# A change to a kernel

A Trainium2 kernel in raw Bass. Each change is traced through the code before it is run; then its result is given, and at the end why.

## The inputs

From the reference program:

~~~python
kernel_name = 'mk_seq_preln_d1_jaxref_r8_34bab7'
~~~

The reference program's inputs, by name, type and shape:

~~~text
L0_attn_x: float32 [2, 2048, 128]
L0_attn_in_W: float32 [128, 128]
L0_attn_in_b: float32 [128]
L0_attn_log_dt: float32 [128]
L0_attn_C: float32 [128, 32, 2]
L0_attn_log_A_real: float32 [128, 32]
L0_attn_A_imag: float32 [128, 32]
L0_attn_D_skip: float32 [128]
L0_attn_glu_W: float32 [256, 128]
L0_attn_glu_b: float32 [256]
L0_attn_out_W: float32 [128, 128]
L0_attn_out_b: float32 [128]
L0_ffn_router_w: float32 [128, 14]
L0_ffn_rms_w: float32 [14, 128]
L0_ffn_w1: float32 [14, 128, 256]
L0_ffn_w2: float32 [14, 256, 128]
L0_ffn_rms_w_s: float32 [2, 128]
L0_ffn_w1_s: float32 [2, 128, 256]
L0_ffn_w2_s: float32 [2, 256, 128]
~~~

## The kernel

This version passes the check below. Parts that the changes do not touch are left out, as marked.

~~~python
from contextlib import ExitStack
import numpy as np
import concourse.bass as bass
from concourse import mybir
F32 = mybir.dt.float32
U32 = mybir.dt.uint32
ALU = mybir.AluOpType
ACT = mybir.ActivationFunctionType
AX = mybir.AxisListType
P = 128
LN_EPS = 1e-5
RMS_EPS = 1.1920929e-07
PI = float(np.pi)
MAGIC = 12582912.0
LOG2E = float(np.log2(np.e))
LN2_HI = 0.693359375
LN2_LO = float(np.log(2.0) - 0.693359375)
TWO_PI = 6.2831850
FACT = [1.0, 1.0, 2.0, 6.0, 24.0, 120.0, 720.0, 5040.0, 40320.0, 362880.0]
def build_kernel(nc, x, in_w, in_b, log_dt, c_par, log_a, a_imag, d_skip, glu_w, glu_b,
                 out_w, out_b, router_w, rms_w, w1, w2, rms_ws, w1s, w2s, out):
    B, L, D = x.shape
    N = a_imag.shape[1]
    NT = B * L // P
    NC = L // P
    NPAIR = D // 2
    NG, HG = 4, D // 4
    PG = HG // 2
    NX = D // 4
    E, ES, HID = w1.shape[0], w1s.shape[0], w1.shape[2]
    EA, HC = E + ES, HID // P
    TOKENS = B * L
    ROUTES = 2 * TOKENS
    STEP = 6
    NBLK = -(-(ROUTES // P + E - 1) // STEP) * STEP
    UNROLL = 2 * STEP
    LOOPS = (NBLK - STEP) // UNROLL
    LOADS = NBLK - STEP + UNROLL
    RB = TOKENS // P + 1
    NULL = E * RB
    NROW = (NULL + 1) * P
    ROW = D + 2
    NOWHERE = 1 << 20
# ... lines 44 to 55 stand in the diff
        def sb(name, shape, dt=F32):
            return ctx.enter_context(nc.sbuf_tensor(name, shape, dt))
        def sem(name):
            return ctx.enter_context(nc.semaphore(name))
        bank = [ctx.enter_context(nc.psum_tensor(f"bank{i}", [P, 512], F32)) for i in range(8)]
        x_sb = sb("x_sb", [P, NT, D])
        xn = sb("xn", [P, NT, D])
        xnT = sb("xnT", [P, 2, 512])
        u = sb("u", [P, D, NT])
        v1 = sb("v1", [P, D, 2, N])
        v2 = sb("v2", [P, NPAIR, P])
        area = sb("area", [P, 13312])
        v2_flat = v2[:].rearrange("p q s -> p (q s)")
        xn_flat = xn[:].rearrange("p i d -> p (i d)")
        abb = [a_.rearrange("p (h c) -> p h c", h=HG) for a_ in
               (area[:, 0:2048], area[:, 2048:4096], xn_flat[:, 0:2048], xn_flat[:, 2048:4096])]
        mag = area[:, 4096:8192].rearrange("p (g m) -> p g m", g=NG)
        trig = [t_.rearrange("p (r m) -> p r m", r=2) for t_ in
                (area[:, 8192:10240], area[:, 10240:12288], area[:, 0:2048], area[:, 2048:4096])]
        rnd = area[:, 12288:13312]
        s_bd = sb("s_bd", [P, NPAIR, 2, NT])
        st = sb("st", [P, 2, NX, NT])
        v1_flat = v1[:].rearrange("p h r n -> p (h r n)")
        hank = [h_.rearrange("p (h t) -> p h t", h=HG)
                for h_ in (area[:, 8192:12288], xn_flat, area[:, 0:4096], area[:, 4096:8192])]
        yq = area[:, 0:4096]
# ... lines 82 to 87 left out
        sg = v2_flat[:, 6144:7168].rearrange("p (z m) -> p z m", z=2)
        ga = v2_flat[:, 7168:8192].rearrange("p (z m) -> p z m", z=2)
        hx = area[:, 0:NT * 2 * ROW].rearrange("p (i k c) -> p i k c", i=NT, k=2)
        u_flat = u[:].rearrange("p h c -> p (h c)")
        lg, lgm, gt = [u_flat[:, 64 * i:64 * i + TILES * E].rearrange("p (i e) -> p i e", e=E) for i in range(3)]
        oh, sel = [u_flat[:, 192 + 128 * i:192 + 128 * i + 2 * TILES * E].rearrange("p (k i e) -> p k i e", k=2, e=E)
                   for i in range(2)]
        seen, upto, first = [u_flat[:, 448 + 128 * i:448 + 128 * i + (TILES + 1) * E].rearrange("p (e i) -> p e i", e=E)
                             for i in range(3)]
        best = u_flat[:, 896:896 + 8 * TILES].rearrange("p (i n) -> p i n", i=TILES)
        which = u_flat[:, 960:960 + 8 * TILES].bitcast(U32).rearrange("p (i n) -> p i n", i=TILES)
        x2T = u_flat[:, 2048:3072].rearrange("p (z m) -> p z m", z=2)
        w2h = u_flat[:, 3584:4096].rearrange("p (e d) -> p e d", e=ES * HC)
        ended = u_flat[:, 1024:1024 + E]
        cols = u_flat[:, 1056:1058]
# ... lines 103 to 109 stand in the diff
        yl = area[:, 0:8192].rearrange("p (k i d) -> p k i d", k=2, i=NT)
        ident = sb("ident", [P, P])
        exch = sb("exch", [P, P])
        srow = sb("srow", [P, 1])
        halfpi = sb("halfpi", [P, 1])
        zero = sb("zero", [P, 1])
        spare = sb("spare", [P, 1])
        inb_bc = sb("inb_bc", [P, D])
        outb_bc = sb("outb_bc", [P, D])
        glub = sb("glub", [P, 2])
        dskip = sb("dskip", [P, NG])
        wnat = v2[:, NPAIR - 4:NPAIR, :]
        wT = sb("wT", [P, 4, P])
        p33 = sb("p33", [P, N + 1])
        z33 = sb("z33", [P, N + 1])
# ... lines 125 to 149 left out
        stats = sb("stats", [P, NT, 6])
        mv = sb("mv", [P, NT, 2])
        ve = sb("ve", [P, NT])
        wsum = sb("wsum", [P, 1])
        rstdr = sb("rstdr", [P, NT])
        shift = sb("shift", [P, CH, 4])
        glubh = sb("glubh", [P, 1])
        rs0 = sb("rs0", [P, NT])
        rs1 = sb("rs1", [P, NT])
        rstd = sb("rstd", [P, NT])
        nmr = sb("nmr", [P, NT])
        rs2 = sb("rs2", [P, NT])
        rs1p = sb("rs1p", [P, NT])
        cbig_flat = cbig[:].rearrange("p q m -> p (q m)")
        upper, ones = cbig_flat[:, 0:P], cbig_flat[:, P:2 * P]
        iota_e, region = cbig_flat[:, 256:256 + E], cbig_flat[:, 272:272 + E]
        xinit = sb("xinit", [P, ROW])
# ... lines 167 to 173 stand in the diff
        gsum = sb("gsum", [P, TILES])
        e14 = [sb(f"e14_{i}", [P, E]) for i in range(4)]
        pos = area[:, 12824:12888].bitcast(U32).rearrange("p (k i) -> p k i", k=2)
        etab = sb("etab", [P, NBLK + STEP], U32)
# ... lines 178 to 185 stand in the diff
        kp_dram = nc.dram_tensor("kp_dram", [NG * P, 256], F32, kind="Internal")
        par_in = sem("par_in")
        x_in = [sem(f"x_in{g}") for g in range(4)]
        w_in = sem("w_in")
        b_in = sem("b_in")
        const_ready = sem("const_ready")
        pool_step = sem("pool_step")
        dve_step = sem("dve_step")
        act_step = sem("act_step")
        ab_ready = sem("ab_ready")
        ab_out = sem("ab_out")
        abb_in = [sem(f"abb_in{g}") for g in range(NG)]
        abb_used = sem("abb_used")
        turns_ready = sem("turns_ready")
        psin_ready = sem("psin_ready")
# ... lines 201 to 260 left out
        ids_ready = sem("ids_ready")
# ... lines 262 to 284 left out
        so_ps = sem("so_ps")
        so_added = sem("so_added")
        rows_out = sem("rows_out")
        xs_in = [sem(f"xs_in{z}") for z in range(UNROLL)]
# ... lines 289 to 296 left out
        yb_out = [sem(f"yb_out{z}") for z in range(STEP)]
        low_in = [sem(f"low_in{c}") for c in range(CH // 2)]
# ... lines 299 to 301 left out
        def in_bank(u_):
            if WOVEN <= u_ < SH_FIRST:
# ... lines 304 to 323 left out
        def _(sp):
# ... lines 325 to 328 left out
            def load_x(g):
                sp.dma_start(x_sb[:, 8 * g:8 * g + 8, :], x_tok[:, 8 * g:8 * g + 8, :]).then_inc(x_in[g], 16)
# ... lines 331 to 364 left out
            for e in range(0, SP_PADS, 4):
                _, ends = nc.values_load_multi_w_load_instructions(
                    ptab[0:1, e:min(e + 4, SP_PADS)], engines=[mybir.EngineType.SP], min_val=0, max_val=(NULL - 1) * P)
                for r in ends:
                    sp.dma_start(xs_dram.ap()[bass.ds(r, P), :], xinit[:]).then_inc(pads_out, 16)
            sp.wait_ge(btab_ready, 1)
            sp.wait_ge(pads_out, 16 * (E + 1))
            xs_rows = xs_dram.ap().rearrange("(b p) c -> p b c", p=P)
            def load_rows(first, z0, routed=None, n=4):
                _, places = nc.values_load_multi_w_load_instructions(
                    btab[0:1, bass.ds(first, n)], engines=[mybir.EngineType.SP], min_val=0, max_val=NULL)
                if routed is not None:
                    sp.wait_ge(rows_out, routed)
                for z, r in enumerate(places, z0):
                    sp.dma_start(xs[:, z, :], xs_rows[:, bass.ds(r, 1), :]
                                 .rearrange("p b c -> p (b c)")).then_inc(xs_in[z], 16)
            for z in range(0, UNROLL, 4):
# ... lines 382 to 388 stand in the diff
            with sp.Fori(0, LOOPS - 1) as it:
                for z in range(0, UNROLL, 4):
                    sp.wait_ge(yb_ready, it * UNROLL + (z + 4 + 2))
                    load_rows(it * UNROLL + (UNROLL + z), z)
            sp.wait_ge(yb_ready, (LOOPS - 1) * UNROLL + 4 + 2)
            load_rows(LOOPS * UNROLL, 0)
            sp.wait_ge(yb_ready, (LOOPS - 1) * UNROLL + 6 + 2)
            load_rows(LOOPS * UNROLL + 4, 4, n=2)
            for z in range(STEP, STEP + 4):
                sp.wait_ge(xs_in[z], 16 * LOOPS)
                sp.nop().then_inc(xs_in[z], 16)
            for z, r in enumerate(low):
                sp.wait_ge(yb_out[z], r)
            for c in range(CH // 2):
                rows = slice(8 * c, 8 * c + 8)
                sp.dma_start(yl[:, 0, rows], y_tok[:, 0, rows]).then_inc(low_in[c], 16)
            for z, r in enumerate(high):
                sp.wait_ge(yb_out[z], r)
            for c in range(CH):
                rows = slice(4 * c, 4 * c + 4)
                sp.dma_start(yl[:, 1, rows], y_tok[:, 1, rows]).then_inc(high_in[c], 16)
            out_tok = out.rearrange("b (c p) d -> p (b c) d", p=P)
            for c in range(CH):
                rows = slice(4 * c, 4 * c + 4)
                sp.wait_ge(sum_ready, c + 1)
                sp.dma_start(out_tok[:, rows], x_sb[:, rows]).then_inc(out_done, 16)
# ... lines 415 to 421 stand in the diff
            g_ = nc.gpsimd
            steps = [0]
            def link(ins):
                steps[0] += 1
                ins.then_inc(pool_step, 1)
                pool.wait_ge(pool_step, steps[0])
            link(g_.memset(ident[:], 0.0))
            link(g_.affine_select(out=ident[:], in_=ident[:], compare_op=ALU.not_equal, fill=1.0,
                                  base=0, pattern=[[-1, P]], channel_multiplier=1))
            link(g_.memset(exch[:], 0.0))
            link(g_.affine_select(out=exch[:], in_=exch[:], compare_op=ALU.not_equal, fill=1.0,
                                  base=-(P - 1), pattern=[[1, P]], channel_multiplier=1))
            link(g_.iota(srow[:], pattern=[[0, 1]], base=0, channel_multiplier=1,
                         allow_small_or_imprecise_dtypes=True))
            g_.memset(halfpi[:], PI / 2)
            link(g_.memset(zero[:], 0.0))
            g_.memset(dskip[:], 0.0).then_inc(dskip_zero, 1)
            link(g_.memset(xinit[:], 0.0))
            g_.memset(xinit[:, D:D + 1].bitcast(U32), NOWHERE).then_inc(xinit_ready, 1)
            link(g_.memset(cbig[:], 0.0))
            g_.engine_nop().then_inc(const_ready, 1)
            tt, ts = g_.tensor_tensor, g_.tensor_scalar
# ... lines 444 to 490 left out
            g_.engine_nop().then_inc(q_ready, 1)
            pool.wait_ge(u_ps, 8)
            g_.memset(ksb, 0.0).then_inc(ksb_zero, 1)
            pool.wait_ge(k_ps, NG)
            link(g_.memset(ones, 1.0))
            link(g_.affine_select(out=upper, in_=ones, compare_op=ALU.is_gt, fill=0.0,
                                  base=0, pattern=[[1, P]], channel_multiplier=-1))
            g_.iota(iota_e, pattern=[[1, E]], base=0, channel_multiplier=0, allow_small_or_imprecise_dtypes=True)
            g_.iota(region, pattern=[[RB * P, E]], base=0, channel_multiplier=0,
                    allow_small_or_imprecise_dtypes=True).then_inc(iota_ready, 1)
            pool.wait_ge(y_ps, 1)
            pool.wait_ge(b_in, 48)
            pool.wait_ge(x0_ready, 2)
            for g in range(4):
                rows = slice(8 * g, 8 * g + 8)
                g_.tensor_tensor(x_sb[:, rows], x_sb[:, rows], outb_bc[:].unsqueeze(1).broadcast_to([P, 8, D]),
# ... lines 507 to 513 stand in the diff
            g_.memset(first[:, :, 0:1], 0.0).then_inc(iota_ready, 1)
            pool.wait_ge(ids_ready, 1)
            for c in range(CH):
                pool.wait_ge(hx_ready, c + 1)
                pool.wait_ge(pos_ready, c + 1)
                for i in range(TILES * c, TILES * c + TILES):
                    for k in range(2):
                        pool.indirect_dma_start(out=xs_dram.ap(), out_offset=bass.IndirectOffsetOnAxis(ap=pos[:, k, i:i + 1], axis=0),
                                                in_=hx[:, i, k, :], in_offset=None, bounds_check=NROW - 1,
                                                oob_is_err=False).then_inc(rows_out, 16)
            last_row = pool.to_reg(ROUTES - 1)
# ... lines 525 to 531 stand in the diff
            with pool.Fori(0, LOOPS) as it:
# ... lines 533 to 539 stand in the diff
            steps = [0]
            def link(ins):
                steps[0] += 1
                ins.then_inc(dve_step, 1)
                dve.wait_ge(dve_step, steps[0])
            v.memset(s_bd[:], 0.0).then_inc(sbd_zero, 1)
            dve.wait_ge(w_in, 48)
            link(v.tensor_reduce(out=wsum[:], in_=wnat[:, 0, :], axis=AX.X, op=ALU.add))
            link(v.tensor_scalar(wsum[:], wsum[:], 1.0 / D, None, ALU.mult))
            v.tensor_scalar(wnat[:, 0, :], wnat[:, 0, :], wsum[:, 0:1], None, ALU.subtract).then_inc(centred, 1)
            dve.wait_ge(par_in, 64)
            link(v.tensor_scalar(p33[:], p33[:], -87.0, 88.0, ALU.max, ALU.min))
            link(v.tensor_scalar(z33[:], p33[:], LOG2E, MAGIC + 127.0, ALU.mult, ALU.add))
            link(v.tensor_scalar(q33[:], z33[:], -(MAGIC + 127.0), None, ALU.add))
            link(v.scalar_tensor_tensor(out=r33[:], in0=q33[:], scalar=-LN2_HI, in1=p33[:], op0=ALU.mult, op1=ALU.add))
            link(v.scalar_tensor_tensor(out=r33[:], in0=q33[:], scalar=-LN2_LO, in1=r33[:], op0=ALU.mult, op1=ALU.add))
# ... lines 556 to 559 left out
            link(v.tensor_scalar(z33[:].bitcast(U32), z33[:].bitcast(U32), 23, None, ALU.logical_shift_left))
# ... lines 561 to 565 left out
            link(v.tensor_scalar(fr[:, 1, :], ab[:, 1, :], float(P), None, ALU.mult))
            link(v.tensor_scalar(frq[:], fr[:], MAGIC, None, ALU.add))
            link(v.tensor_scalar(frq[:], frq[:], -MAGIC, None, ALU.add))
            link(v.tensor_tensor(fr[:], fr[:], frq[:], ALU.subtract))
            v.tensor_scalar(frq[:].bitcast(U32), fr[:].bitcast(U32), 0x7FFFFFFF, None, ALU.bitwise_and).then_inc(turns_ready, 1)
# ... lines 571 to 574 left out
            def ln_stats(g):
                dve.wait_ge(x_in[g], 16)
                for i in range(8 * g, 8 * g + 8):
                    last = v.bn_stats(stats[:, i, :], x_sb[:, i, :])
                link(last)
            def ln_scale():
# ... lines 581 to 586 left out
                link(v.scalar_tensor_tensor(out=y1, in0=y2, scalar=1.0 / D, in1=y1, op0=ALU.mult, op1=ALU.add))
                link(v.tensor_scalar(ve[:], y1, LN_EPS, None, ALU.add))
                link(v.tensor_scalar(y0.bitcast(U32), ve[:].bitcast(U32), -0.5, RSQRT_SEED, ALU.mult, ALU.add))
# ... lines 590 to 600 left out
            def reversed_roots():
                dve.wait_ge(rev_ps, 1)
                link(v.tensor_copy(rstdr[:], bank[0][:, 0:NT]))
            def table_args(g):
# ... lines 605 to 610 left out
                link(v.tensor_scalar(rv, f, srow[:, 0:1], MAGIC, ALU.mult, ALU.add))
                link(v.tensor_scalar(rnd, rnd, -MAGIC, None, ALU.add))
# ... lines 613 to 615 left out
                v.tensor_scalar(trig[g][:, 0].bitcast(U32), trig[g][:, 1].bitcast(U32), 0x7FFFFFFF, None,
# ... lines 617 to 656 left out
            def weigh_states(g):
                dve.wait_ge(b_ps, g + 1)
                x_ = slice(8 * g, 8 * g + 8)
                shape = [P, 2, 8, NT]
# ... lines 661 to 688 left out
            for i in range(25, NT):
                last = v.tensor_scalar(x_sb[:, i, :], x_sb[:, i, :], rs1p[:, i:i + 1], nmr[:, i:i + 1], ALU.mult, ALU.add)
# ... lines 691 to 701 left out
            def over_experts(a):
                return a.unsqueeze(2).broadcast_to([P, TILES, E])
            after, nb, cnb, wgt = [x_[:] for x_ in e14]
# ... lines 705 to 709 left out
            def chunk_step(c, r, unit):
                norm, routes = c < CH, 0 <= r < CH
                if norm:
                    k = slice(TILES * c, TILES * c + TILES)
                    src, y0, tmp, root = vars2[:, c], root0[:, c], roott[:, c], roots[:, c]
                if routes:
                    kr = slice(TILES * r, TILES * r + TILES)
                    dve.wait_ge(r_ps, r + 1)
                    v.tensor_tensor(lg, bank[1][:, 0:TILES * E].rearrange("p (i e) -> p i e", e=E),
                                    over_experts(roots[:, r, 1]), ALU.mult)
                    v.drain()
                    for i in range(TILES):
                        v.max(best[:, i, :], lg[:, i, :])
                if norm:
                    dve.wait_ge(o_ps, c + 1)
                    v.tensor_tensor(x_sb[:, k], bank[4][:].rearrange("p (i d) -> p i d", i=TILES), x_sb[:, k],
                                    ALU.add).then_inc(x2_ready, 1)
                v.drain()
                if routes:
# ... lines 729 to 732 left out
                    for i in range(TILES):
                        v.max_index(which[:, i, :], best[:, i, :], lg[:, i, :])
                if norm:
                    for i in range(TILES * c, TILES * c + TILES):
                        v.bn_stats(stats[:, i, :], x_sb[:, i, :])
# ... lines 738 to 740 left out
                if routes:
                    chosen = which[:, :, 0:2].rearrange("p i k -> p k i").unsqueeze(3).broadcast_to([P, 2, TILES, E])
                    v.tensor_tensor(oh, iota_e.unsqueeze(1).unsqueeze(1).broadcast_to([P, 2, TILES, E]), chosen, ALU.is_equal)
                if norm:
                    for i in range(TILES * c, TILES * c + TILES):
                        v.bn_aggr(mv[:, i, :], stats[:, i, :])
                v.drain()
                if routes:
                    v.tensor_tensor(seen[:, :, 1:TILES + 1].rearrange("p e i -> p i e"), oh[:, 0], oh[:, 1], ALU.add)
                if norm:
                    v.tensor_scalar(vars2[:, c, 1], mv[:, k, 1], LN_EPS, None, ALU.add)
                    v.tensor_scalar(vars2[:, c, 0], mv[:, k, 1], 1.0 + RMS_EPS, RMS_EPS * LN_EPS, ALU.mult, ALU.add)
                v.drain()
                if routes:
                    v.tensor_tensor_scan(upto.rearrange("p e i -> p (e i)"), first.rearrange("p e i -> p (e i)"),
                                         seen.rearrange("p e i -> p (e i)"), 0.0, ALU.mult, ALU.add)
                if norm:
                    v.tensor_scalar(y0.bitcast(U32), src.bitcast(U32), -0.5, RSQRT_SEED, ALU.mult, ALU.add)
# ... lines 759 to 765 stand in the diff
                    v.scalar_tensor_tensor(out=tmp, in0=src, scalar=-0.703952253, in1=y0, op0=ALU.mult, op1=ALU.mult)
                    v.drain()
                    v.tensor_tensor(tmp, tmp, y0, ALU.mult)
                    v.drain()
                    v.scalar_tensor_tensor(out=y0, in0=tmp, scalar=1.68191391, in1=y0, op0=ALU.add, op1=ALU.mult)
                if routes:
                    if not norm:
# ... lines 773 to 782 stand in the diff
                if r == CH - 1:
                    dve.wait_ge(count_ps, 1)
                    v.tensor_copy(after, bank[1][:, 0:E])
                v.drain()
                if r == CH - 1:
                    v.tensor_copy(ptab[0:1], after[0:1]).then_inc(ptab_ready, 1)
                if routes:
                    with nc.allow_low_precision(reason="the sums are whole numbers"):
                        v.tensor_reduce(pos[:, :, kr], sel, AX.X, ALU.add)
                    dve.wait_ge(ex_ready, r + 1)
                    v.tensor_reduce(total[:], gt, AX.X, ALU.add)
                if norm:
                    v.tensor_tensor(tmp, src, y0, ALU.mult)
                v.drain()
                if routes:
# ... lines 798 to 806 left out
                if routes:
                    v.reciprocal(hx[:, kr, 0, D + 1], gsum[:])
# ... lines 809 to 811 left out
                if routes:
                    v.tensor_tensor(hx[:, kr, 1, D + 1], hx[:, kr, 0, D + 1], e2[:], ALU.mult).then_inc(pos_ready, 1)
# ... lines 814 to 818 left out
            def add_looped(u_):
                dve.wait_ge(so_ps, u_ + 1)
                row = x_sb[:, bass.ds(u_, 1), :].rearrange("p i d -> p (i d)")
                v.tensor_tensor(row, bank[7][:, P:P + D], row, ALU.add).then_inc(so_added, 1)
            def add_group(u_, n):
                dve.wait_ge(so_ps, u_ + n)
                v.tensor_tensor(x_sb[:, u_:u_ + n], bank[out_bank(u_)][:, out_at(u_):out_at(u_) + P * n]
                                .rearrange("p (i d) -> p i d", i=n), x_sb[:, u_:u_ + n], ALU.add).then_inc(so_added, n)
            dve.wait_ge(rwm_ps, 1)
            v.scalar_tensor_tensor(out=rw[:], in0=bank[1][:, 0:E], scalar=-1.0 / D, in1=rw[:],
# ... lines 829 to 832 left out
            for i in range(CH + 1):
# ... lines 834 to 836 left out
                if 3 <= i < CH:
                    add_group(i - 3, 1)
# ... lines 839 to 843 left out
            v.tensor_scalar(nb, nb, MAGIC, None, ALU.add)
            v.drain()
            v.tensor_scalar(nb, nb, -MAGIC, None, ALU.add)
            v.drain()
            v.tensor_tensor_scan(cnb, ones[:, 0:E], nb, 0.0, ALU.mult, ALU.add)
            v.tensor_scalar(wgt, nb, -1.0, float(RB), ALU.mult, ALU.add)
            v.drain()
            v.tensor_scalar(wgt[:, E - 1:E], nb[:, E - 1:E], 0.0, float(2 * NULL), ALU.mult, ALU.add)
            v.tensor_scalar(ended, cnb, srow[:, 0:1], None, ALU.is_le)
            v.drain()
            v.tensor_reduce(cols[:, 0:1], ended[:, 0:E - 1], AX.X, ALU.add)
            v.tensor_tensor(nb, ended, wgt, ALU.mult)
            v.drain()
            v.tensor_reduce(cols[:, 1:2], nb, AX.X, ALU.add)
            v.drain()
            v.tensor_tensor(cols[:, 1:2], cols[:, 1:2], srow[:], ALU.add).then_inc(cols_ready, 1)
            dve.wait_ge(rows_ps, 1)
# ... lines 861 to 873 stand in the diff
            v.engine_nop().then_inc(yb_ready, 2)
            def fetch_weights(at, z):
                r = dve.value_load(etab[0:1, bass.ds(at, 1)], min_val=0, max_val=(E - 1) * HID)
                v.tensor_copy(wc[:, z % STEP], v1_flat.rearrange("p (w m) -> p w m", w=2)[:, :, bass.ds(r, HID)]).then_inc(wc_ready, 1)
            dve.wait_ge(w1_ready, CH)
            dve.wait_ge(ew2_in, 16 * 2 * HC)
            fetch_weights(0, 0)
            fetch_weights(1, 1)
            add_group(WOVEN - 3, 3)
# ... lines 883 to 913 stand in the diff
        def _(act):
            a = nc.scalar
            steps = [0]
            def link(ins):
                steps[0] += 1
                ins.then_inc(act_step, 1)
                act.wait_ge(act_step, steps[0])
            act.dma_start(wnat[:, 0, :], in_w).then_inc(w_in, 16)
            act.dma_start(wnat[:, 1:3, :], glu_w.rearrange("(c p) h -> p c h", p=P)).then_inc(w_in, 16)
            act.dma_start(wnat[:, 3, :], out_w).then_inc(w_in, 16)
            act.dma_start(inb_bc[:], in_b.partition_broadcast(P)).then_inc(b_in, 16)
            act.dma_start(outb_bc[:], out_b.partition_broadcast(P)).then_inc(b_in, 16)
            act.dma_start(glub[:], glu_b.rearrange("(c p) -> p c", p=P), allow_slow_non_contiguous=True).then_inc(b_in, 16)
            act.dma_start(rmsn[0:E, :], rms_w).then_inc(rms_in, 16)
            act.dma_start(rmsn[E:EA, :], rms_ws).then_inc(rms_in, 16)
# ... lines 929 to 950 left out
            a.activation(mag128[:], ab[:, 0, :], ACT.Exp, scale=float(P))
# ... lines 952 to 971 left out
            def add_norm(lo, hi):
                for i in range(lo, hi):
                    last = a.activation(x_sb[:, i, :], x_sb[:, i, :], ACT.Identity, bias=nmr[:, i:i + 1],
# ... lines 975 to 1036 left out
            def normalise(c):
                act.wait_ge(scale_ready, c + 1)
                k = slice(4 * c, 4 * c + 4)
                for i in range(4):
                    last = a.activation(hx[:, 4 * c + i, 0, 0:D], x_sb[:, 4 * c + i, :], ACT.Identity,
# ... lines 1042 to 1044 left out
                a.copy(hx[:, k, 1, 0:D], hx[:, k, 0, 0:D]).then_inc(hx_ready, 1)
# ... lines 1046 to 1053 left out
            def tanh_shared(u_):
                act.wait_ge(sh_ps, u_ + 1)
                if u_ >= 3:
                    act.wait_ge(so_ps, u_ - 2)
# ... lines 1058 to 1095 left out
            def silu_shared(u_, z):
                act.wait_ge(sh_ps, u_ + 1)
                a.activation(ysh[:, z % 2].rearrange("p e m -> p (e m)"), bank[6][:], ACT.Silu).then_inc(sh_ready, 1)
# ... lines 1099 to 1101 left out
            for u_ in range(WOVEN, SH_FIRST):
                act.wait_ge(sh_ps, u_ + 1)
                act.wait_ge(so_ps, u_ - 2)
                a.activation(half[u_ % 3].rearrange("p e m -> p (e m)"), bank[in_bank(u_)][:], ACT.Silu).then_inc(sh_ready, 1)
                e = SP_PADS + u_ - WOVEN
                if e < E:
                    if e == SP_PADS:
                        act.wait_ge(ptab_ready, 1)
                    r = act.value_load(ptab[0:1, e:e + 1], min_val=0, max_val=(NULL - 1) * P)
                    act.dma_start(xs_dram.ap()[bass.ds(r, P), :], xinit[:]).then_inc(pads_out, 16)
            a.nop().then_inc(xt_ready, 2)
            a.nop().then_inc(act_ready, 2)
            def copy_xsT(q, p):
                act.wait_ge(xt_ps, q + 1)
                act.wait_ge(hid_ps, q + 1)
                a.copy(xsT[:, p % 3], bank[p % 2][:, 0:2 * P]).then_inc(xt_ready, 1)
            def silu(q, p):
                act.wait_ge(hid_ps, q + 4)
                act.wait_ge(yb_ps, q + 1)
                a.activation(act_sb[:, p % 3], bank[2 + p % 2][:], ACT.Silu).then_inc(act_ready, 1)
            copy_xsT(0, 0)
            copy_xsT(1, 1)
            silu(0, 0)
# ... lines 1125 to 1137 stand in the diff
            pe.wait_ge(const_ready, 1)
            pe.wait_ge(w_in, 48)
            pe.wait_ge(centred, 1)
            for c in range(4):
                last = tr(bank[4][:, P * c:P * c + P], wnat[:, c, :], ident[:])
            last.then_inc(wT_ps, 1)
            def turn_x(i):
                if i % 2 == 0:
                    pe.wait_ge(x_in[i // 2], 16)
                if i >= 2:
                    pe.wait_ge(xnT_ready, i - 1)
                for c in range(4):
                    last = mm(bank[i % 2][:, P * c:P * c + P], x_sb[:, 4 * i + c, :], exch[:], start=True, stop=True)
                last.then_inc(xnT_ps, 1)
            def project_in(i):
# ... lines 1153 to 1195 left out
            for i in range(8):
                if i < 7:
                    turn_x(i + 1)
                if i == 6:
                    pe.wait_ge(xnT_ready, 7)
                    pe.wait_ge(scaled, 1)
                    mm(bank[0][:, 0:NT], exch[:], rstd[:], start=True, stop=True).then_inc(rev_ps, 1)
# ... lines 1203 to 1277 left out
            def turn_h0(c):
# ... lines 1279 to 1282 left out
                for q in range(4):
                    last = tr(bank[0][:, P * q:P * q + P], hx[:, 4 * c + q, 0, 0:D], ident[:])
                last.then_inc(hT_ps, 1)
            def turn_x2(c):
# ... lines 1287 to 1289 left out
                if c >= 4:
                    pe.wait_ge(so_added, c - 3)
                for q in range(4):
                    last = tr(bank[5][:, P * q:P * q + P], x_sb[:, 4 * c + q, :], ident[:])
                last.then_inc(x2T_ps, 1)
            def route(c):
# ... lines 1296 to 1299 left out
                for i in range(TILES):
                    last = mm(bank[1][:, E * i:E * i + E], x2T[:, c % 2, P * i:P * i + P], rw[:], start=True, stop=True)
                last.then_inc(r_ps, 1)
            def count_routes(c):
# ... lines 1304 to 1306 left out
                here = bank[7][:, 0:TILES * E]
                mm(here, upper, seen[:, :, 1:TILES + 1].rearrange("p e i -> p i e"), start=True, stop=False)
                mm(here, ones, upto[:, :, 0:TILES].rearrange("p e i -> p i e"), start=False, stop=True).then_inc(rank_ps, 1)
# ... lines 1310 to 1330 left out
            def shared_out(u_):
                if u_ < WOVEN:
                    pe.wait_ge(gated, u_ + 1)
                    pe.wait_ge(x2T_ready, min(u_ + 4, CH))
                    if u_ == WOVEN - 3:
                        pe.wait_ge(so_added, u_)
# ... lines 1337 to 1342 left out
                elif u_ == WOVEN + 8:
                    pe.wait_ge(so_added, WOVEN)
                for e in range(ES * HC):
                    last = mm(bank[out_bank(u_)][:, out_at(u_):out_at(u_) + D], half[u_ % 3][:, e, :],
                              w2h[:, e, :] if u_ < WOVEN else w2_sb[:, E + e // HC, e % HC, :],
                              start=(e == 0), stop=(e == ES * HC - 1))
                last.then_inc(so_ps, 1)
# ... lines 1350 to 1352 left out
            for i in range(CH + 1):
# ... lines 1354 to 1369 left out
                if i == CH:
                    mm(bank[1][:, 0:E], ones, upto[:, :, TILES], start=True, stop=True).then_inc(count_ps, 1)
# ... lines 1372 to 1392 left out
            for u_ in range(WOVEN + 1, SH_FIRST):
                shared_out(u_)
                if u_ + 3 < SH_FIRST:
                    shared_in(u_ + 3)
            pe.wait_ge(sh_ready, SH_FIRST)
            pe.wait_ge(x2_ready, CH)
            def shared_in_loop(u_):
                pe.wait_ge(sh_ready, u_)
                for e in range(ES * HC):
                    last = mm(bank[6][:, P * e:P * e + P], w1_sb[:, E + e // HC, P * (e % HC):P * (e % HC) + P],
                              h0T[:, bass.ds(u_ * P, P)], start=True, stop=True)
                last.then_inc(sh_ps, 1)
            def shared_out_loop(u_, z):
                pe.wait_ge(sh_ready, u_ + 1)
                for e in range(ES * HC):
                    last = mm(bank[7][:, P:P + D], ysh[:, z % 2, e, :],
                              w2_sb[:, E + e // HC, e % HC, :], start=(e == 0), stop=(e == ES * HC - 1))
# ... lines 1410 to 1416 stand in the diff
                pe.wait_ge(xt_ready, q + 1)
                for j in range(2):
                    last = tr(bank[p % 2][:, P * j:P * j + P], xs[:, (2 * p + j) % UNROLL, 0:D], ident[:])
                last.then_inc(xt_ps, 1)
            def first_matrix(q, p):
                pe.wait_ge(xt_ready, q + 3)
                pe.wait_ge(wc_ready, q * 2 + 2)
                pe.wait_ge(act_ready, q + 1)
                for j in range(2):
                    for c in range(HC):
                        last = mm(bank[2 + p % 2][:, HID * j + P * c:HID * j + P * c + P],
                                  wc[:, (2 * p + j) % STEP, 1, P * c:P * c + P], xsT[:, p % 3, P * j:P * j + P],
                                  start=True, stop=True)
                last.then_inc(hid_ps, 1)
            def second_matrix(q, p, kept=None):
                pe.wait_ge(act_ready, q + 3)
                if kept is not None:
                    pe.wait_ge(yb_ready, kept)
                for j in range(2):
                    for c in range(HC):
                        last = mm(bank[4 + p % 2][:, D * j:D * j + D], act_sb[:, p % 3, HID * j + P * c:HID * j + P * c + P],
                                  wc[:, (2 * p + j) % STEP, 0, P * c:P * c + P], start=(c == 0), stop=(c == HC - 1))
# ... lines 1439 to 1449 stand in the diff
                    turn_rows(it * (UNROLL // 2) + (g + 2), it * 16 + 16 * (1 + 2 * (g + 2) // UNROLL), g + 2)
# ... lines 1451 to 1460 stand in the diff
def kernel(**inputs):
    import concourse.bacc as bacc
    from concourse.bass_utils import run_bass_kernel_spmd
    nc = bacc.Bacc("TRN2", target_bir_lowering=False, num_devices=1)
    arrays, args = {}, []
    for name in _INS:
        a = np.ascontiguousarray(inputs[name])
        arrays[f"in_{name}"] = a
        args.append(nc.dram_tensor(f"in_{name}", a.shape, mybir.dt.from_np(a.dtype), kind="ExternalInput").ap())
    out = nc.dram_tensor("out_x", (2, 2048, 128), F32, kind="ExternalOutput").ap()
    build_kernel(nc, *args, out)
    r = run_bass_kernel_spmd(nc, [arrays], core_ids=[0])
    return r.results[0]["out_x"]
~~~

## The check

Each version is built for the chip and then run in the instruction-level simulator with its race detector on. The run must end, and the outputs must be finite and agree with the reference within bounds. A version can fail by a data race, a semaphore race, a deadlock, NaN or inf, wrong values, a read of memory that it has not written, or a refusal by the build. The simulator fills memory that was never written with NaN and refuses most reads of bytes that still belong to an earlier tile.

## Change 1, to the kernel above

~~~diff
--- before.py
+++ after.py
@@ -44,12 +44,13 @@
     CH = NT // 4
     TILES = 4
     RSQRT_SEED = float(0x5F1FFFF9)
-    SH_FIRST, SH_LOOP = 20, 2
+    SH_FIRST, SH_FILL, SH_LOOP = 18, 2, 2
+    SH_BASE = SH_FIRST + SH_FILL
     WOVEN = 8
     SP_PADS = E - 4
     IN_BANKS, OUT_BANKS = (2, 0, 6), (3, 4, 5)
     HALF = NC // 2
-    assert SH_FIRST + SH_LOOP * LOOPS == NT
+    assert SH_BASE + SH_LOOP * LOOPS == NT
     assert (NBLK - STEP) % UNROLL == 0 and (B, L, D, N) == (2, 2048, 128, 32) and (E, ES, HID) == (14, 2, 256)
     ctx = ExitStack()
     with ctx:
@@ -103,7 +104,7 @@
         xs = area[:, NT * 2 * ROW:NT * 2 * ROW + UNROLL * ROW].rearrange("p (z c) -> p z c", z=UNROLL)
         xsT = xn_flat[:, 0:768].rearrange("p (z c) -> p z c", z=3)
         act_sb = xn_flat[:, 768:2304].rearrange("p (z c) -> p z c", z=3)
-        yb = area[:, 11032:11032 + STEP * D].rearrange("p (z c) -> p z c", z=STEP)
+        yb = u_flat[:, 1088:1088 + UNROLL * D].rearrange("p (z c) -> p z c", z=UNROLL)
         ysh = area[:, 11800:12824].rearrange("p (z e m) -> p z e m", z=2, e=ES * HC)
         half = [ysh[:, 0], ysh[:, 1], u_flat[:, 3072:3584].rearrange("p (e m) -> p e m", e=ES * HC)]
         wc = v2_flat[:, 5120:8192].rearrange("p (z w c) -> p z w c", z=STEP, w=2)
@@ -167,7 +168,7 @@
         rw = sb("rw", [P, E])
         rmsn = st[0:EA, 1, 24:28, :].rearrange("p x c -> p (x c)")
         rmsT = sb("rmsT", [P, EA])
-        ybi = sb("ybi", [P, STEP])
+        ybi = u_flat[:, 2640:2640 + UNROLL]
         less = sb("less", [P, TILES])
         e2 = sb("e2", [P, TILES])
         total = sb("total", [P, TILES])
@@ -178,8 +179,8 @@
         btab = sb("btab", [P, LOADS], U32)
         ptab = sb("ptab", [P, E], U32)
         last_of = area[:, 12888:12888 + 2 * STEP].rearrange("p (k z) -> p k z", k=2)
-        falls = area[:, 12904:12904 + TILES]
-        ltab = sb("ltab", [P, 2, STEP], U32)
+        higher = area[:, 12912:12912 + 2 * TILES].rearrange("p (i k) -> p i k", k=2)
+        ltab = area[:, 12920:12920 + 2 * STEP].bitcast(U32).rearrange("p (k z) -> p k z", k=2)
         xs_dram = nc.dram_tensor("xs_dram", [NROW, ROW], F32, kind="Internal")
         y_dram = nc.dram_tensor("y_dram", [ROUTES, D], F32, kind="Internal")
         ab_dram = nc.dram_tensor("ab_dram", [D, 2 * N], F32, kind="Internal")
@@ -382,7 +383,7 @@
                 load_rows(z, z, 16 * 2 * NT if z == 0 else None)
             def written(k, least):
                 _, counts = nc.values_load_multi_w_load_instructions(
-                    ltab[0:1, k], engines=[mybir.EngineType.SP], min_val=16 * (least // STEP), max_val=16 * (NBLK // STEP))
+                    ltab[0:1, k], engines=[mybir.EngineType.SP], min_val=32 * (least // UNROLL), max_val=32 * (LOOPS + 1))
                 return counts
             sp.wait_ge(ltab_ready, 1)
             low, high = written(0, TOKENS // P), written(1, ROUTES // P)
@@ -415,7 +416,7 @@
             for z in range(UNROLL):
                 sp.wait_ge(xs_in[z], 16 * (LOOPS + (z < STEP + 4)))
             for z in range(STEP):
-                sp.wait_ge(yb_out[z], 16 * (NBLK // STEP))
+                sp.wait_ge(yb_out[z], 32 * (LOOPS + (z < STEP // 2)))
             sp.wait_ge(out_done, 16 * CH)
         @block.gpsimd
         def _(pool):
@@ -507,7 +508,7 @@
                                  ALU.add).then_inc(r0_ready, 1)
             pool.wait_ge(yq_ps, 8)
             ids = hx[:, :, :, D:D + 1].bitcast(U32).rearrange("p i k o -> p i (k o)")
-            g_.iota(ids, pattern=[[1, NT], [TOKENS, 2]], base=0, channel_multiplier=NT).then_inc(ids_ready, 1)
+            g_.iota(ids, pattern=[[1, NT], [0, 2]], base=0, channel_multiplier=NT).then_inc(ids_ready, 1)
             pool.wait_ge(t0_ps, NG)
             g_.iota(seen[:, :, 0], pattern=[[RB, E]], base=0, channel_multiplier=0, allow_small_or_imprecise_dtypes=True)
             link(g_.memset(first, 1.0))
@@ -525,7 +526,7 @@
             def send_block(z):
                 pool.indirect_dma_start(out=y_dram.ap(), out_offset=bass.IndirectOffsetOnAxis(ap=ybi[:, z:z + 1].bitcast(U32), axis=0),
                                         in_=yb[:, z, :], in_offset=None, bounds_check=last_row,
-                                        oob_is_err=False).then_inc(yb_out[z], 16)
+                                        oob_is_err=False).then_inc(yb_out[z // 2], 16)
             for z in range(STEP):
                 pool.wait_ge(yb_ready, z + 1 + 2)
                 send_block(z)
@@ -533,7 +534,7 @@
                 for z in range(UNROLL):
                     pool.wait_ge(yb_ready, it * UNROLL + (STEP + z + 1 + 2))
                     g_.sem_inc(pool_turn, 1)
-                    send_block(z % STEP)
+                    send_block((STEP + z) % UNROLL)
         @block.vector
         def _(dve):
             v = nc.vector
@@ -759,7 +760,7 @@
                 v.drain()
                 if routes:
                     v.tensor_copy(seen[:, :, 0], upto[:, :, TILES]).then_inc(m_ready, 1)
-                    v.tensor_tensor(falls, which[:, :, 0], which[:, :, 1], ALU.is_gt)
+                    v.tensor_tensor(higher, which[:, :, 0:2], which[:, :, 1::-1], ALU.is_gt)
                 if c == CH:
                     gate_shared(WOVEN - 2)
                 if norm:
@@ -773,10 +774,8 @@
                         v.drain()
                     if r == 0:
                         dve.wait_ge(ids_ready, 1)
-                    for j in range(2):
-                        slot_id = hx[:, kr, j, D:D + 1].bitcast(U32).rearrange("p i o -> p (i o)")
-                        v.scalar_tensor_tensor(out=slot_id, in0=falls, scalar=float(TOKENS * (1 - 2 * j)), in1=slot_id,
-                                               op0=ALU.mult, op1=ALU.add)
+                    slot_id = hx[:, kr, :, D:D + 1].bitcast(U32).rearrange("p i k o -> p i (k o)")
+                    v.scalar_tensor_tensor(out=slot_id, in0=higher, scalar=float(TOKENS), in1=slot_id, op0=ALU.mult, op1=ALU.add)
                     dve.wait_ge(rank_ps, r + 1)
                     slot = bank[7][:, 0:TILES * E].rearrange("p (i e) -> p i e", e=E).unsqueeze(1).broadcast_to([P, 2, TILES, E])
                     v.tensor_tensor(sel, oh, slot, ALU.mult)
@@ -861,13 +860,13 @@
             v.tensor_scalar(etab[0:1, :], bank[1][0:1, P:P + NBLK + STEP], float(HID), None, ALU.mult)
             v.tensor_scalar(btab[0:1, :], bank[1][0:1, 2 * P:2 * P + LOADS], float(NULL), None, ALU.min)
             for k in range(2):
-                v.tensor_scalar(last_of[0:1, k], iota_e[0:1, 0:STEP], cnb[0:1, E - 2 + k:E - 1 + k], -1.0 / STEP,
+                v.tensor_scalar(last_of[0:1, k], iota_e[0:1, 0:UNROLL:2], cnb[0:1, E - 2 + k:E - 1 + k], -1.0 / UNROLL,
                                 ALU.subtract, ALU.mult)
             v.drain()
             v.engine_nop().then_inc(btab_ready, 1)
-            v.tensor_scalar(last_of[0:1], last_of[0:1], (STEP - 1) / STEP - 0.5 + 1.0 / (2 * STEP), MAGIC, ALU.add, ALU.add)
+            v.tensor_scalar(last_of[0:1], last_of[0:1], (UNROLL - 1) / UNROLL - 0.5 + 1.0 / (2 * UNROLL), MAGIC, ALU.add, ALU.add)
             v.drain()
-            v.tensor_scalar(ltab[0:1], last_of[0:1], -MAGIC, 16.0, ALU.add, ALU.mult)
+            v.tensor_scalar(ltab[0:1], last_of[0:1], -MAGIC, 32.0, ALU.add, ALU.mult)
             v.drain()
             v.engine_nop().then_inc(ltab_ready, 1)
             dve.wait_ge(o_ps, CH)
@@ -883,31 +882,42 @@
             fetch_weights(2, 2)
             fetch_weights(3, 3)
             for u_ in range(WOVEN, SH_FIRST, 4):
-                add_group(u_, 4)
+                add_group(u_, min(4, SH_FIRST - u_))
                 if u_ == WOVEN:
                     fetch_weights(4, 4)
                     fetch_weights(5, 5)
             def finish_pair(q, p):
-                row, z = 2 * p % UNROLL, 2 * p % STEP
+                row = z = 2 * p % UNROLL
                 dve.wait_ge(yb_ps, q + 4)
                 v.tensor_copy(ybi[:, z:z + 2].bitcast(U32), xs[:, row:row + 2, D].bitcast(U32))
                 v.tensor_tensor(yb[:, z:z + 2], bank[4 + p % 2][:, 0:2 * D].rearrange("p (j d) -> p j d", j=2),
                                 xs[:, row:row + 2, D + 1:D + 2].broadcast_to([P, 2, D]), ALU.mult).then_inc(yb_ready, 2)
                 for j in range(2):
                     fetch_weights(q * 2 + (STEP + j), z + j)
+            def finish_again(q, p, sent):
+                dve.wait_ge(yb_out[p], sent)
+                finish_pair(q, p)
+            for p in range(STEP):
+                finish_pair(p, p)
+                if 1 <= p <= SH_FILL:
+                    add_looped(SH_FIRST + p - 1)
+            add_looped(SH_BASE)
+            with dve.Fori(0, LOOPS - 1) as it:
+                for p in range(UNROLL // 2):
+                    finish_again(it * (UNROLL // 2) + (STEP + p), p, it * 32 + 32)
+                    if p % 3 == 2:
+                        add_looped(it * SH_LOOP + (SH_BASE + 1 + p // 3))
             for p in range(STEP // 2):
-                finish_pair(p, p)
-            with dve.Fori(0, LOOPS) as it:
-                for p in range(UNROLL // 2):
-                    for j in range(2):
-                        dve.wait_ge(yb_out[(2 * p + j) % STEP], it * (16 * UNROLL // STEP) + 16 * (1 + (2 * p + j) // STEP))
-                    finish_pair(it * (UNROLL // 2) + (STEP // 2 + p), STEP // 2 + p)
-                    if p % 3 == 2:
-                        add_looped(it * SH_LOOP + (SH_FIRST + p // 3))
+                finish_again((LOOPS - 1) * (UNROLL // 2) + STEP + p, p, 32 * LOOPS)
+            add_looped(NT - 1)
             for c in range(CH):
                 rows = slice(4 * c, 4 * c + 4)
-                dve.wait_ge(low_in[c // 2], 16)
-                link(v.tensor_tensor(x_sb[:, rows], x_sb[:, rows], yl[:, 0, rows], ALU.add))
+                if c % 2 == 0:
+                    dve.wait_ge(low_in[c // 2], 16)
+                last = v.tensor_tensor(x_sb[:, rows], x_sb[:, rows], yl[:, 0, rows], ALU.add)
+            link(last)
+            for c in range(CH):
+                rows = slice(4 * c, 4 * c + 4)
                 dve.wait_ge(high_in[c], 16)
                 v.tensor_tensor(x_sb[:, rows], x_sb[:, rows], yl[:, 1, rows], ALU.add).then_inc(sum_ready, 1)
         @block.scalar
@@ -1125,13 +1135,16 @@
             for p in range(STEP // 2):
                 copy_xsT(p + 2, p + 2)
                 silu(p + 1, p + 1)
+                if p < SH_FILL:
+                    act.wait_ge(so_ps, SH_FIRST + p - 1)
+                    silu_shared(SH_FIRST + p, p)
             with act.Fori(0, LOOPS) as it:
                 for p in range(UNROLL // 2):
                     copy_xsT(it * (UNROLL // 2) + (STEP // 2 + p + 2), STEP // 2 + p + 2)
                     silu(it * (UNROLL // 2) + (STEP // 2 + p + 1), STEP // 2 + p + 1)
                     if p % 3 == 0:
-                        act.wait_ge(so_ps, it * SH_LOOP + (SH_FIRST + p // 3 - 1))
-                        silu_shared(it * SH_LOOP + (SH_FIRST + p // 3), p // 3)
+                        act.wait_ge(so_ps, it * SH_LOOP + (SH_BASE + p // 3 - 1))
+                        silu_shared(it * SH_LOOP + (SH_BASE + p // 3), p // 3)
         @block.tensor
         def _(pe):
             mm, tr = nc.tensor.matmul, nc.tensor.transpose
@@ -1410,7 +1423,6 @@
                 last.then_inc(so_ps, 1)
             pe.nop().then_inc(hid_ps, 3)
             pe.nop().then_inc(yb_ps, 3)
-            pe.wait_ge(so_added, SH_FIRST)
             def turn_rows(q, loads, p):
                 for j in range(2):
                     pe.wait_ge(xs_in[(2 * p + j) % UNROLL], loads)
@@ -1439,11 +1451,18 @@
                 last.then_inc(yb_ps, 1)
             turn_rows(0, 16, 0)
             turn_rows(1, 16, 1)
+            pe.wait_ge(so_added, SH_FIRST)
             first_matrix(0, 0)
             for p in range(STEP // 2):
                 turn_rows(p + 2, 16, p + 2)
                 first_matrix(p + 1, p + 1)
                 second_matrix(p, p, 2 * p if p else None)
+                if p >= 1:
+                    if p >= 2:
+                        pe.wait_ge(so_added, SH_FIRST + p - 1)
+                    shared_out_loop(SH_FIRST + p - 1, p - 1)
+                if p < SH_FILL:
+                    shared_in_loop(SH_FIRST + p)
             with pe.Fori(0, LOOPS) as it:
                 for p in range(UNROLL // 2):
                     g = STEP // 2 + p
@@ -1451,10 +1470,10 @@
                     first_matrix(it * (UNROLL // 2) + (g + 1), g + 1)
                     second_matrix(it * (UNROLL // 2) + g, g, it * UNROLL + 2 * g)
                     if p % 3 == 0:
-                        shared_in_loop(it * SH_LOOP + (SH_FIRST + p // 3))
+                        shared_in_loop(it * SH_LOOP + (SH_BASE + p // 3))
                     if p % 3 == 1:
-                        pe.wait_ge(so_added, it * SH_LOOP + (SH_FIRST + p // 3))
-                        shared_out_loop(it * SH_LOOP + (SH_FIRST + p // 3), p // 3)
+                        pe.wait_ge(so_added, it * SH_LOOP + (SH_BASE + p // 3))
+                        shared_out_loop(it * SH_LOOP + (SH_BASE + p // 3), p // 3)
 _INS = ['L0_attn_x', 'L0_attn_in_W', 'L0_attn_in_b', 'L0_attn_log_dt', 'L0_attn_C', 'L0_attn_log_A_real',
         'L0_attn_A_imag', 'L0_attn_D_skip', 'L0_attn_glu_W', 'L0_attn_glu_b', 'L0_attn_out_W', 'L0_attn_out_b',
         'L0_ffn_router_w', 'L0_ffn_rms_w', 'L0_ffn_w1', 'L0_ffn_w2', 'L0_ffn_rms_w_s', 'L0_ffn_w1_s', 'L0_ffn_w2_s']
~~~

### Trace

1. Hunks in order.
- Constants: SH_FIRST 18, SH_FILL 2, SH_BASE 20.
- `yb` moves to u_flat 1088:2624 (12 slots) and `ybi` to 2640:2652.
- `falls` becomes `higher` (area 12912:12920), and `ltab` moves to area 12920:12932.
- SP: bounds of `written` and the final `yb_out` waits.
- Pool: `ids` iota with step 0 over k; `yb_out[z // 2]`; slot `(STEP + z) % UNROLL`.
- DVE routing: `higher`, and one `slot_id` add in place of two.
- DVE counts: `last_of` and `ltab` use UNROLL and 32.
- DVE blocks: `min(4, SH_FIRST - u_)`, `finish_again`, peeled head and tail, and a low/high pass with a single `link`.
- ACT: two peeled `silu_shared` calls.
- PE: the `so_added` wait moves below two `turn_rows`; peeled shared_in/shared_out on banks 6 and 7.

2. Constants. ROUTES/P + E - 1 = 64 + 13 = 77, so NBLK = 78, LOOPS = 6, LOADS = 84, and there are 39 pairs. 20 + 2·6 = 32 = NT, so the assert holds.

3. Do the moved buffers collide? `cols` ends at 1058 and `yb` starts at 1088. `yb` and `ybi` cover part of `x2T` (2048:3072). PE's last read of `x2T` in `route` precedes `r_ps` = CH, which DVE awaits in `chunk_step` before any `finish_pair`. `half[2]` starts at 3072. `pos` ends at 12888, `last_of` at 12900, `higher` at 12920 and `ltab` at 12932, below 13312. Some alias definitions are left out and are not judged.

4. Route ids. Slot k gains 4096 when its expert is the higher of the two. The old code started at 4096·k and swapped when slot 0 was higher, so the values are equal. `which[:, :, 1::-1]` names elements 1 and 0 and has shape [P,4,2] like its partner. A step of -1 is an ordinary access pattern; the printed lines do not show how the builder treats that slice. Drains separate the write of `higher` from its read.

5. Count table. `last_of` = (n - 2z)/12. Adding 11/12 - 0.5 + 1/24 and rounding gives the ceiling: k = 0 gives 0.458 → 0, k = 1 gives 0.542 → 1, k = 12 gives 1.458 → 1. For low n = 32, z = 5, ceil(22/12) = 2 gives 64, and min_val is 32·2 = 64. For high n = 64, z = 5 gives 5·32 = 160, again the minimum. For n = 77, z = 2 gives 7·32 = 224 and z = 3 gives 192. Final sends per semaphore are 7 pairs for z < 3 and 6 otherwise, so every wait is reachable. `iota_e[0:1, 0:12:2]` stays within E = 14.

6. Can two DMAs on one `yb_out` satisfy a wait early? The Trainium skill's DMA page warns of exactly this for a shared semaphore. Pair q puts 2·16 on `yb_out[q % 6]`. The next pair on it is published only after `dve.wait_ge(yb_out[p], sent)` with all 32 of each earlier pair counted. q = 6 waits 32, q = 35 (it=4, p=5) waits 160, and q = 36 waits 192. Each threshold needs both DMAs of every earlier pair.

7. Pair indices. Head q = 0..5, loop 6..35, tail 36..38. Bank 4 + p%2 and rows 2p%12 match q. Pool sends block 6 + 12·it + z from slot (6+z)%12, which is block mod 12. `fetch_weights` reaches 38·2 + 7 = 83 in an `etab` of 84.

8. The moved PE wait. `turn_rows(0)` and `(1)` write banks 0 and 1 before `so_added` ≥ 18. ACT's bank 0 reads are covered by `sh_ready` ≥ 18. DVE's reads of bank 1 into etab/btab precede `btab_ready`, then SP's loads, then `xs_in`. Bank 3, an output bank, is written only by `first_matrix`, after the wait. No collision arises here.

9. Peeled shared work.
- PE p=0 issues shared_in(18). ACT needs `so_ps` ≥ 17, so shared_out(16), last reader of `ysh[:, 1]`, and 15, of `ysh[:, 0]`, are done.
- p=1: shared_out(18) needs `sh_ready` 19, then shared_in(19).
- p=2: PE waits `so_added` ≥ 19. DVE supplies it after `finish_pair(1)`, needing `yb_ps` ≥ 5, already issued.
- `first_matrix(3)` needs `wc_ready` 8, from `finish_pair(0)`. This makes progress.

10. Main loop and deadlock.
- it=0, p=1: `so_added` ≥ 20 comes after `finish_pair(2)`.
- p=4: ≥ 21 comes after `finish_pair(5)`, and second_matrix(5) was issued at p=2.
- it=5, p=4: ≥ 31 needs `add_looped(30)` after pair 35, issued at p=2.
- The tail adds row 31 with `so_ps` ≥ 32. No cycle appears.

11. Final DVE passes. The sequence is now:
`add_looped(NT - 1)`: `v.tensor_tensor(row, bank[7]..., row, ALU.add).then_inc(so_added, 1)` writes x_sb row 31.
Then eight `last = v.tensor_tensor(x_sb[:, rows], x_sb[:, rows], yl[:, 0, rows], ALU.add)`, with `link(last)` after the eighth.
c = 7 reads and rewrites rows 28..31. Which wait on DVE requires completion of `add_looped(31)`? The removed code had `link(...)` on every c, so the link at c=0 made DVE wait for a later instruction before c=7. That link is gone.

12. Could `low_in[3]` supply the order? SP issues that DMA after waits on `yb_out`, which depend on Pool's sends. Those depend on `yb_ready`, whose last increment is in `finish_pair(38)`, ahead of `add_looped(31)` in DVE order. Nobody waits for `so_added` = 32: PE's last wait is 31. No drain or link stands between. Row 30 differs: PE waits `so_added` ≥ 31 before shared_out(31), and DVE waits on its `so_ps`.

13. Does queue order suffice? The Trainium skill's Vector engine page says the DRAIN after an op does not make a same-engine read-after-write safe, and that a semaphore is wanted; on silicon an intervening op removed the stale read. Seven adds stand between, so silicon values would likely be right. A detector based on explicit ordering still sees row 31 written and then read unordered. Many of the kernel's other dependent DVE pairs carry `link` or `v.drain()`, which suggests the check demands explicit order.

14. High pass. `link(last)` waits for c=7, and in-order completion is relied on elsewhere (`ln_stats` links only the last). The high adds are ordered after the low ones.

15. Weighing. Counts, slots and progress close. What stays open is the same-engine read-after-write on x_sb row 31, present on every schedule. The forecast is a data race reported at the c=7 low add; the doubt is whether intervening instructions satisfy the detector. The reversed slice is a smaller build risk.

Verdict before the run: it fails with a data race (chance of passing: 36 in 100).

### Result

The version failed with a data race.

~~~text
RaceCondition: Single-core race (core 0)
READ(x_sb) without proper synchronization with prior op WRITE(x_sb) which is DVE instruction #817, but this READ is only synchronized with DVE instructions through #808.
Prior Instruction I-3060 : DVE TensorTensor wait:S[so_ps]>=32 out=[dt.float32@x_sb_set+3968:[[4096, 128], [1, 128]]] in=[dt.float32@bank7_set+128:[[512, 128], [1, 128]], dt.float32@x_sb_set+3968:[[4096, 128], [1, 128]]] op=AluOpType.add  update:S[so_added]++1
Current Instruction I-3072 : DVE TensorTensor out=[dt.float32@x_sb_set+3584:[[4096, 128], [1, 512]]] in=[dt.float32@x_sb_set+3584:[[4096, 128], [1, 512]], dt.float32@area_set+3584:[[13312, 128], [1, 512]]] op=AluOpType.add  update:S[dve_step]++1
~~~

## Trying a fix

Steps 11 to 13 found it: I-3060, instruction #817, is `add_looped(NT - 1)` writing row 31 at `x_sb_set+3968`; I-3072 is the low add at c=7, ordered only through #808. One completion fence between them must replace the removed per-chunk `link`.

~~~diff
--- before.py
+++ after.py
@@ -911,4 +911,5 @@
                 finish_again((LOOPS - 1) * (UNROLL // 2) + STEP + p, p, 32 * LOOPS)
             add_looped(NT - 1)
+            v.drain()
             for c in range(CH):
                 rows = slice(4 * c, 4 * c + 4)
~~~

The drain stands after the last routed-pair code and before all eight low adds, so the write of row 31 is complete before c=7 reads it. The kernel already separates dependent DVE instructions in `chunk_step` this way. It changes no semaphore count or buffer and waits on nothing from another engine after `so_ps` reaches 32. The remaining risk is a fault in the final high pass or output stores that the early stop hid; their printed waits look complete. Chance of passing: 91 in 100.

The patched version passed the check.

The run confirms that an explicit `v.drain()` before the low pass is the order the detector lacked; the patched version was not run on a chip. It cures the fault, and holds back seven low adds that do not read row 31. Placed just before the c = 7 add, it would cover the same read without standing before those seven; that place was not run. The batched `link(last)` and the rest of the change stay. No run tested any hunk alone.

## Why change 1 failed

The deciding rule comes from the message and from the Trainium skill's Vector engine page: queue order and the DRAIN that follows each op do not make a same-engine read-after-write safe. That page also measured that one intervening DVE op removes the stale read. Seven adds intervene, so likely only the checker objects. On a chip that was not run. Before the change, the wait in the c = 6 `link` covered the looped add too.

The trace in hindsight. The forecast was right: steps 11 and 12 decided it.

Step 8 says of bank 3 that it "is written only by `first_matrix`". `OUT_BANKS` is (3, 4, 5), so earlier `shared_out` groups likely write it too; `out_bank` is left out. This does not touch the cause.

The result settles step 13's doubt: seven intervening adds do not satisfy the detector. The failing run had already got past the build, so the builder takes the reversed slice `1::-1`. The patched version's pass shows that the slice's values, the slots, the counts and the peeled waits hold together in the simulator. Steps 3 and 8 rested partly on left-out alias and bank-choice lines.

To carry over. When several DVE ops that each had a completion wait are batched under one final wait, or a producer is moved next to them, check that every earlier DVE write whose bytes they read or overwrite is covered by some wait or explicit drain on that engine. Of an engine's own earlier compute, its wait on a DMA covers only what it issued up to the increment that led to that DMA.
